# A change to a kernel

A Trainium2 kernel in raw Bass. Each change is traced through the code before it is run; then its result is given, and at the end why.

## The inputs

From the reference program:

~~~python
kernel_name = 'mk_seq_preln_d2_jaxref_r8_3e2ecb'
~~~

The reference program's inputs, by name, type and shape:

~~~text
L0_attn_inputs: float32 [4, 512, 128]
L0_attn_A: float32 [128]
L0_attn_BC: float32 [128, 128]
L0_ffn_wqkv: float32 [2, 128, 1536]
L0_ffn_q_scale: float32 [2, 64]
L0_ffn_k_scale: float32 [2, 64]
L0_ffn_wo: float32 [2, 512, 128]
L0_ffn_ln_g: float32 [2, 128]
L0_ffn_ln_b: float32 [2, 128]
L0_ffn_w1: float32 [2, 128, 682]
L0_ffn_b1: float32 [2, 682]
L0_ffn_w2: float32 [2, 341, 128]
L0_ffn_b2: float32 [2, 128]
L1_attn_Wq: float32 [128, 128]
L1_attn_bq: float32 [128]
L1_attn_Wk: float32 [128, 128]
L1_attn_bk: float32 [128]
L1_attn_Wv: float32 [128, 1024]
L1_attn_bv: float32 [1024]
L1_attn_gamma: float32 [128]
L1_attn_beta: float32 [128]
L1_ffn_gate_w: float32 [128, 32]
L1_ffn_shared_gate_w: float32 [128, 256]
L1_ffn_shared_up_w: float32 [128, 256]
L1_ffn_shared_down_w: float32 [256, 128]
L1_ffn_routed_gate_w: float32 [32, 128, 256]
L1_ffn_routed_up_w: float32 [32, 128, 256]
L1_ffn_routed_down_w: float32 [32, 256, 128]
~~~

## The kernel

This version passes the check below. Parts that the changes do not touch are left out, as marked.

~~~python
import concourse.bass as bass
from concourse import mybir
from contextlib import ExitStack
FP = mybir.dt.float32
BF = mybir.dt.bfloat16
I32 = mybir.dt.int32
U32 = mybir.dt.uint32
ALU = mybir.AluOpType
ACT = mybir.ActivationFunctionType
AX = mybir.AxisListType
P = 128
BATCH, SEQ = 4, 512
TOK = BATCH * SEQ
NT = SEQ // P
TILES = TOK // P
# ... lines 16 to 33 left out
EXP, INTER = 32, 256
IC = INTER // P
SLOT_TILES = TILES + EXP - 1
# ... lines 37 to 53 left out
def build(nc, A, out):
    with ExitStack() as ctx:
# ... lines 56 to 59 left out
        region_a = sb("region_a", [P, EXP * 2 * INTER])
        region_d = sb("region_d", [P, EXP * IC * P + 88])
# ... lines 62 to 74 left out
        ZEROS = 4 * ROW
        zeros = part(region_a, ZEROS)
# ... lines 77 to 90 left out
        xr = sb("xr", [P, TILES, P])
# ... lines 92 to 140 left out
        att = y[1]
        ones_f = sb("ones_f", [P, EXP])
        sel = sb("sel", [P, 2, 2 * (VG + 1)])
        ones_row = hT[1][0:NSH, 320:320 + P // 2].bitcast(BF)
        gate_w = hT[1][:, 384:384 + EXP]
# ... lines 146 to 154 left out
        wgu = region_a[:, :].rearrange("p (e n) -> p e n", e=EXP)
        wd = region_d[:, 0:EXP * IC * P].rearrange("p (e c n) -> p e c n", e=EXP, c=IC)
        rows_m = region_b[:, half_st:half_st + TILES * ROW].rearrange("p (t c) -> p t c", t=TILES)
# ... lines 158 to 161 left out
        consts, tri_f = region_r[:, 768:896 + TILES], region_r[:, 896 + TILES:1024 + TILES]
        tri = region_r[:, 1040:1104].bitcast(BF)
        ones_b = region_r[:, 1104:1168].bitcast(BF)
        slot_id = region_r[:, 1168:1168 + AHEAD].bitcast(U32)
        hot = region_r[:, 1184:1440].bitcast(BF).rearrange("p (t e) -> p t e", t=TILES)
        silu_s = qk_f
        act_s = [region_b[:, at:at + 1024].rearrange("p (c t) -> p c t", c=IC) for at in (5120, 9344)]
        y_g = region_b[:, 0:2048].rearrange("p (t c) -> p t c", t=TILES)
        m1, m2 = region_r[:, 2048:2560], region_r[:, 2560:3072]
        m3 = region_r[0:1, 3072:3072 + (LOOP_TILES + AHEAD) * EXP]
# ... lines 172 to 175 left out
        act_r = [region_r[:, 6400 + i * INTER:6400 + (i + 1) * INTER] for i in range(2)]
        actT = [region_r[:, 6912 + i * INTER:6912 + (i + 1) * INTER] for i in range(2)]
        ys = [region_r[:, 7424 + i * P:7424 + (i + 1) * P] for i in range(AHEAD)]
        warm2 = hT[1][:, 448:449]
        rmax, rev2, esc, score, slot_f = (region_b[:, 8608 + i * TILES:8608 + (i + 1) * TILES] for i in range(5))
        slot_i = region_b[:, 8688:8704].bitcast(U32)
        ntile, incl, base_e = (region_b[:, 8704 + i * EXP:8704 + (i + 1) * EXP] for i in range(3))
        exp_of_f = region_b[0:1, 8800:8800 + LOOP_TILES + AHEAD]
        exp_of = region_b[0:1, 8864:8864 + LOOP_TILES + AHEAD].bitcast(I32)
        xs_dram = nc.dram_tensor("xs_dram", (SLOT_ROWS, ROW), FP).ap()
        y_dram = nc.dram_tensor("y_dram", (AHEAD + TOK, P), FP).ap()
        base_c = region_r[:, 0:NT * 2 * DH].rearrange("p (t z d) -> p t z d", t=NT, z=2)
        base_s = region_r[:, 512:1024].rearrange("p (t z d) -> p t z d", t=NT, z=2)
        scales = region_r[:, 1024:1024 + LAYERS * 4 * DH].rearrange("p (l c z d) -> p l c z d", l=LAYERS, c=2, z=2)
        mask_f = region_r[:, 2048:2048 + 2 * P].rearrange("p (m k) -> p m k", m=2)
        ps = ctx.enter_context(nc.psum_tensor("ps", [P, 8 * BANK], FP))
        def bank(n, width=BANK, of=1):
            return ps[:, n * BANK:n * BANK + width * of]
        S = {n: sem(n) for n in (
            "x_in", "small_in", "warm", "ones_f", "w_in", "tabs", "idn", "zero_p",
            "ln_turn", "norm_turn", "v_turn", "ln_stats", "ln_mv", "ln_eps", "ln_rstd", "ln_out",
            "xnT_mm", "scanned", "bc_mm", "x1", "yT_mm", "hT_lo", "hT_hi",
            "qk_mm", "v_mm", "squared", "ssq", "ssq_c", "length", "root", "newton", "rnormed", "normed", "rot_a", "rot_bb", "rotated",
            "v_sb", "qkT_mm", "qkT_sb", "s_mm", "smax", "diffed", "pT_mm", "exped", "o_mm",
            "o_rec", "o_norm", "oT_mm", "oT_sb", "wo_mm", "y_att", "hs_top", "based_y", "based", "hnT_mm", "hnT_sb",
            "up_mm", "gelued", "acted", "down_mm", "y_out", "stored")}
        v_off_in = [sem(f"v_off_in{s}") for s in range(2)]
        hs_in = [sem(f"hs_in{s}") for s in range(2)]
        T = {n: sem("l1_" + n) for n in (
            "w_in", "wv_in", "wv", "q_bias", "vv", "ones_row", "zero", "ones", "xn_mm", "xn_sb", "qk_mm", "v_mm", "v_sb", "part", "rest", "parts", "stored",
            "d_mm", "mx", "ms_mm", "ms_part", "ms_sb", "f_mm", "ex", "pv", "at_sb", "sel_mm", "rec", "att", "x3")}
# ... lines 207 to 213 stand in the diff
        gathered = [sem(f"moe_gathered{i}") for i in range(BATCH)]
        ys_out = [sem(f"moe_ys_out{i}") for i in range(AHEAD)]
        block = ctx.enter_context(nc.Block())
        def experts(engine, step):
            for r in range(AHEAD):
                step(0, r, False)
            with engine.Fori(1, PASSES - 1) as i:
                for r in range(AHEAD):
                    step(i, r, False)
            for r in range(AHEAD):
                step(PASSES - 1, r, True)
        def l1_steps():
            n = BATCH * 16
            for what, b in (("stat", 0), ("stat", 1), ("apply", 0), ("pre", 0), ("qk", 0), ("split", 0), ("load", 0),
                            ("apply", 1), ("sums", 0), ("val", 0), ("pre", 1), ("stat", 2), ("qk", 1), ("val", 1),
                            ("split", 1), ("load", 1), ("apply", 2), ("pre", 2)):
                yield what, b, 0
            early = {0: (("stat", 3),), 1: (("qk", 2),), 3: (("val", 2), ("apply", 3)), 4: (("split", 2),),
                     5: (("load", 2),), 8: (("pre", 3),), 10: (("qk", 3),), 12: (("split", 3),)}
            late = {17: (("load", 3), ("val", 3)), 50: (("rstat", 0),), 52: (("rapply", 0), ("rstat", 1)),
                    53: (("rpre", 0),), 54: (("rapply", 1), ("rstat", 2)), 55: (("rpre", 1), ("route", 0)),
                    57: (("rapply", 2), ("route", 1)), 58: (("rpre", 2), ("scale", 0)),
                    60: (("route", 2), ("scale", 1)), 62: (("scale", 2),)}
            for m in range(LEAD):
                yield "max", m // 16, m % 16
                if m == 16:
                    yield "shift", 0, 0
                for what, b in early.get(m, ()):
                    yield what, b, 0
            for g in range(n):
                yield "probs", g // 16, g % 16
                m = g + LEAD
                if m < n:
                    yield "max", m // 16, m % 16
                if m % 16 == 0 and 16 < m <= n:
                    yield "shift", m // 16 - 1, 0
                if g % 16 == 1 and g > 16:
                    yield "end", g // 16 - 1, 0
# ... lines 252 to 259 stand in the diff
            return 2 + 2 * (n % 2) if n >= SHARED_EARLY else l1_bank["s_up", n // IC, n % IC]
        l1_bank, turn = {}, 0
        for what, b, i in l1_steps():
            if what in ("pre", "qk", "val", "max", "shift", "probs", "rpre", "route", "s_up"):
                l1_bank[what, b, i] = 2 * (turn % 3)
                turn += 1
        def unit(l, s):
            return 2 * l + s
        def ut(l, s, t):
            return 4 * unit(l, s) + t
        UT = 2 * NT
        NU, NUT = 2 * LAYERS, UT * LAYERS
        NLN = 2 + 2 * LAYERS
        def ln_ffn(l, s):
            return 2 + 2 * l + s
        def norms(it, n):
            return it * NLN + max(n + BATCH, 0) + 1
        def z_pad(v):
            return v[:, :, :, :].rearrange("p t h g -> p (t h g)")
        def xr_tiles(it, s):
            return xr[:, bass.ds(it * (2 * NT) + s * NT, NT), :]
        @block.sync
        def _(sp):
            sp.dma_start(xr[:, :, :], A["x"].rearrange("(t p) c -> p t c", p=P)).then_inc(S["x_in"], 16)
            loads = [(a_col[:, :], A["a"]), (bc_w[:, :], A["bc"]), (base_c, A["tab_c"]), (base_s, A["tab_s"]),
                     (mask_f, A["mask"]), (ln_gb[:, :, :], A["ln_gb"]), (b1[:, :, :, :], A["b1"])]
            for dst, src in loads:
                sp.dma_start(dst, src).then_inc(S["small_in"], 16)
            sp.dma_start(scales, A["scales"].partition_broadcast(P)).then_inc(S["small_in"], 16)
            sp.dma_start(b2[:, :, :], A["b2"].partition_broadcast(P)).then_inc(S["small_in"], 16)
            for l in range(LAYERS):
                sp.dma_start(wqkv[l], A["wqkv"][l, :, :]).then_inc(S["w_in"], 16)
                sp.dma_start(wo[l], A["wo"][l, :, :].rearrange("(c p) n -> p c n", p=P)).then_inc(S["w_in"], 16)
                sp.dma_start(w1[l], A["w1"][l, :, :, :, :]).then_inc(S["w_in"], 16)
                sp.dma_start(w2[l][0:HW], A["w2"][l, :, :, :].rearrange("c p n -> p c n")).then_inc(S["w_in"], 16)
            for dst, src in ((wq, A["wq"]), (wk, A["wk"]), (gb1[:, :], A["gb1"]), (bqk[:, :], A["bqk"]),
                             (sel[:, :, :], A["sel"])):
                sp.dma_start(dst, src).then_inc(T["w_in"], 16)
            sp.wait_ge(M["zeros"], 1)
            n_z = SLOT_ROWS // P * ROW // ZEROS
            sp.dma_start(xs_dram.rearrange("(p r) c -> p (r c)", p=P).rearrange("p (n z) -> p n z", z=ZEROS),
                         zeros.unsqueeze(1).to_broadcast([P, n_z, ZEROS])).then_inc(M["zeroed"], 16)
# ... lines 302 to 317 left out
            def ones_under(k):
                rows = kst[k][KS:KS + NSH, :, :].rearrange("p h (n t) -> p (h n) t", t=P)
                sp.dma_start(rows, ones_row.unsqueeze(1).to_broadcast([NSH, H1 * NT, P])).then_inc(T["ones"], 16)
# ... lines 321 to 323 left out
            sp.dma_start(gate_w, A["gate"]).then_inc(M["w_gate"], 16)
            sp.wait_ge(M["zeroed"], 16)
            gu_chunks = [("gu", 2 * c) for c in range(EXP // 2)]
            chunks = gu_chunks[:14] + [("down", 8 * c) for c in range(4)] + gu_chunks[14:]
            for what, b, i in l1_steps():
                k, g = b % 3, 16 * b + i
                if what == "probs" and g % 3 == 1 and chunks:
# ... lines 331 to 335 left out
                    if kind == "gu":
                        sp.dma_start(wgu[:, e0:e0 + 2, :], A["wgu"][:, e0:e0 + 2, :]).then_inc(M["w_gu"], 16)
                    else:
                        sp.dma_start(wd[:, e0:e0 + 8, :, :], A["wd"][:, e0:e0 + 8, :, :]).then_inc(M["w_d"], 16)
                if what == "probs" and g == 48:
                    sp.wait_ge(T["f_mm"], 48)
                    for dst, src in ((consts, A["consts"]), (tri_f, A["tri"]), (sg, A["sg"]), (su, A["su"]),
                                     (sd, A["sd"].rearrange("(c p) n -> p c n", p=P))):
                        sp.dma_start(dst, src).then_inc(M["w_in"], 16)
# ... lines 345 to 367 left out
            sp.wait_ge(M["scattered"], 16 * TILES)
# ... lines 369 to 397 left out
        def _(pool):
# ... lines 399 to 401 left out
            g.memset(zeros, 0.0).then_inc(M["zeros"], 1)
# ... lines 403 to 409 left out
            def power(it, n):
                pool.wait_ge(S["ln_mv"], norms(it, n + 1))
                g.tensor_tensor(var_eps[n % 2][:, :], mv[n % 2][:, :, 1], eps[:, 0:NT], ALU.add).then_inc(S["ln_eps"], 1)
# ... lines 413 to 424 left out
            with pool.Fori(0, PAIRS) as it:
                for s in range(2):
                    power(it, s)
                for l in range(LAYERS):
# ... lines 429 to 433 left out
                    def refine(u):
                        n = UT * l + u
                        pool.wait_ge(S["root"], after(it, NUT, n + 1))
                        g.tensor_tensor(newton, root, root, ALU.mult).then_inc(S["newton"], 1)
                        pool.wait_ge(S["newton"], after(it, 3 * NUT, 3 * n + 1))
                        g.tensor_tensor(newton, newton, ssum_c[:, :], ALU.mult).then_inc(S["newton"], 1)
                        pool.wait_ge(S["newton"], after(it, 3 * NUT, 3 * n + 2))
                        pool.sem_inc(S["norm_turn"], 1)
                        g.tensor_scalar(newton, newton, -0.5, 1.5, ALU.mult, ALU.add).then_inc(S["newton"], 1)
                        pool.wait_ge(S["newton"], after(it, 3 * NUT, 3 * n + 3))
                        g.tensor_tensor(rnorm[:, :], newton, root, ALU.mult).then_inc(S["rnormed"], 1)
                    def rotate_half(u, half):
# ... lines 446 to 448 left out
                        tab = tab_s[:, l, t, :, half * 32:half * 32 + 32].unsqueeze(2).to_broadcast([P, 2, HEADS, 32])
                        g.tensor_tensor(dst, src, tab, ALU.mult).then_inc(S["rot_bb"], 1)
# ... lines 451 to 462 left out
                    for s in range(2):
# ... lines 464 to 466 left out
                        bb = b2[:, l, :].unsqueeze(1).to_broadcast([P, NT, P])
                        last = g.tensor_tensor(ybase[:, :, :], y[s][:, :, :], bb, ALU.add)
                        if l == LAYERS - 1:
                            last.then_inc(S["based_y"], 1)
                            pool.wait_ge(S["based_y"], after(it, 2, s + 1))
                            last = g.tensor_tensor(ybase[:, :, :], ybase[:, :, :], xr_tiles(it, s), ALU.add)
                        last.then_inc(S["based"], 1)
            pool.wait_ge(S["y_out"], after(PAIRS, NU, 0))
            for what, b, i in l1_steps():
                if what == "stat":
                    n = b
                    pool.wait_ge(S["ln_mv"], norms(PAIRS, n + 1))
                    g.tensor_tensor(var_eps[n % 2][:, :], mv[n % 2][:, :, 1], eps[:, 0:NT], ALU.add).then_inc(T["vv"], 1)
                    pool.wait_ge(T["vv"], 2 * b + 1)
                    g.tensor_tensor(var_eps[n % 2][:, :], var_eps[n % 2][:, :], eps[:, 0:NT], ALU.mult).then_inc(T["vv"], 1)
                    pool.wait_ge(T["vv"], 2 * b + 2)
                    g.tensor_tensor(var_eps[n % 2][:, :], var_eps[n % 2][:, :], mv[n % 2][:, :, 1], ALU.add).then_inc(S["ln_eps"], 1)
                    pool.wait_ge(S["ln_eps"], norms(PAIRS, n + 1))
                    g.tensor_tensor(rstd[n % 2][:, :], var_eps[n % 2][:, :], neg_half[:, 0:NT], ALU.pow).then_inc(S["ln_rstd"], 1)
                if (what, b) == ("stat", 0):
                    g.memset(ones_row, 1.0).then_inc(T["ones_row"], 1)
                    for k in range(3):
                        if k == 2:
                            pool.wait_ge(M["zeroed"], 16)
# ... lines 491 to 494 left out
                if what == "split":
                    for z in range(2):
                        pool.wait_ge(T["part"], 4 * b + z + 1)
                        g.tensor_tensor(qk_f[z], qk_f[z], part_of(z, 0), ALU.subtract).then_inc(T["rest"], 1)
# ... lines 499 to 501 left out
                if what == "rstat":
# ... lines 503 to 505 left out
            pool.wait_ge(M["zeroed"], 16)
            for t in range(TILES):
# ... lines 508 to 531 left out
        def _(a):
# ... lines 533 to 537 left out
            with a.Fori(0, PAIRS) as it:
                for l in range(LAYERS):
# ... lines 540 to 546 left out
                    def heads_sb(u):
                        s, t, n = u // NT, u % NT, UT * l + u
                        a.wait_ge(S["qkT_mm"], after(it, NUT, n + 1))
                        cols = slice(t * P, (t + 1) * P)
                        kcols = slice(WIN + t * P, WIN + (t + 1) * P)
# ... lines 552 to 603 left out
            a.wait_ge(T["w_in"], 5 * 16)
            a.wait_ge(T["q_bias"], 1)
            for what, b, i in l1_steps():
# ... lines 607 to 622 left out
                if what == "split":
                    for z in range(2):
                        a.wait_ge(T["rest"], 2 * b + z + 1)
# ... lines 626 to 635 left out
                if (what, i) == ("probs", 10) or what == "end":
                    hg = int(what == "end")
# ... lines 638 to 641 left out
                if what == "route":
                    a.wait_ge(M["rmax"], b + 1)
                    act_(esc[:, b * NT:(b + 1) * NT], rmax[:, b * NT:(b + 1) * NT], ACT.Exp, scale=-1.0).then_inc(M["esc"], 1)
                if what == "s_up":
                    silu(IC * b + i)
                if what == "rpre":
                    a.wait_ge(M["hT_mm"], b + 1)
                    act_(hT_m[:, b * SEQ:(b + 1) * SEQ], bank(l1_bank[what, b, i]), ACT.Copy).then_inc(M["hT_sb"], 1)
# ... lines 650 to 677 left out
        def _(v):
# ... lines 679 to 693 left out
            def norm_apply(it, n, src, dst):
                v.wait_ge(S["ln_mv"], norms(it, n + 1))
                v.wait_ge(S["ln_rstd"], norms(it, n + 1))
                for t in range(NT):
                    last = d.tensor_scalar(dst[:, t, :], src[:, t, :], mv[n % 2][:, t, 0:1],
                                           rstd[n % 2][:, t:t + 1],
                                           ALU.subtract, ALU.mult)
# ... lines 701 to 711 left out
            def scan(b):
# ... lines 713 to 715 left out
                d.tensor_tensor_scan(hT_scan[b % 2], a_col[:, 0:1].to_broadcast([P, SEQ]), bank(6 + b % 2), 0.0,
                                     ALU.mult, ALU.add).then_inc(S["scanned"], 1)
            def recurrence_out(b):
                v.wait_ge(S["bc_mm"], after(0, 0, b + 1))
                d.tensor_tensor(x_of(b), x_of(b), bank(2 + b % 2).rearrange("p (t c) -> p t c", t=NT),
                                ALU.add).then_inc(S["x1"], 1)
            def tables():
                for m in range(2):
                    d.tensor_copy(mask_b[:, m, :], mask_f[:, m, :])
                for l in range(LAYERS):
                    for z in range(2):
                        d.tensor_tensor(tab_c[:, l, :, z, :], base_c[:, :, z, :],
                                        scales[:, l, 0, z, :].unsqueeze(1).to_broadcast([P, NT, DH]), ALU.mult)
                        last = d.tensor_tensor(tab_s[:, l, :, z, :], base_s[:, :, z, :],
                                               scales[:, l, 1, z, :].unsqueeze(1).to_broadcast([P, NT, DH]), ALU.mult)
# ... lines 731 to 751 left out
            with v.Fori(0, PAIRS) as it:
# ... lines 753 to 756 left out
                for l in range(LAYERS):
# ... lines 758 to 760 left out
                    def squares_sum(u):
                        v.wait_ge(S["squared"], after(it, NUT, UT * l + u + 1))
                        d.tensor_reduce(ssum[:, :], sq.rearrange("p (h d) -> p h d", d=DH), AX.X, ALU.add)\
                         .then_inc(S["ssq"], 1)
                    def normalise(u):
# ... lines 766 to 770 left out
                        d.tensor_tensor(qn[n % 2].rearrange("p (h d) -> p h d", d=DH), qk.rearrange("p (h d) -> p h d", d=DH),
                                        rnorm[:, :].unsqueeze(2).to_broadcast([P, 2 * HEADS, DH]), ALU.mult)\
# ... lines 773 to 778 left out
                    def scale_cos(u):
# ... lines 780 to 782 left out
                        d.tensor_tensor(rot[u % HEADS_LAG].rearrange("p (z h d) -> p z h d", z=2, h=HEADS),
                                        qn[n % 2].rearrange("p (z h d) -> p z h d", z=2, h=HEADS),
                                        tab_c[:, l, t, :, :].unsqueeze(2).to_broadcast([P, 2, HEADS, DH]), ALU.mult)\
                         .then_inc(S["rot_a"], 1)
                    def rotate(u):
# ... lines 788 to 790 left out
                        d.tensor_tensor(rot[u % HEADS_LAG], rot[u % HEADS_LAG], rotb[n % 2], ALU.add).then_inc(S["rotated"], 1)
                    def scores_out(u):
# ... lines 793 to 798 left out
                        d.tensor_tensor(sdiff[n % 2], sc, smx[n % 2][:, :].unsqueeze(2).to_broadcast([P, HEADS, P]),
                                        ALU.subtract).then_inc(S["diffed"], 1)
                    def o_out(u):
# ... lines 802 to 807 left out
                        d.tensor_tensor(o_sb[s][:, t, :].rearrange("p (b h d) -> p b h d", b=2, h=4), ob[:, :, :, 0:DH],
                                        orec[n % 2][:, :, :].unsqueeze(3).to_broadcast([P, 2, 4, DH]), ALU.mult)\
                         .then_inc(S["o_norm"], 1)
                    def y_att(s):
                        v.wait_ge(S["wo_mm"], after(it, NU, unit(l, s) + 1))
                        d.tensor_tensor(y[s][:, :, :], y[s][:, :, :], bank(2 + s).rearrange("p (t c) -> p t c", t=NT),
                                        ALU.add).then_inc(S["y_att"], 1)
# ... lines 815 to 821 left out
                    def gated_l0(m):
# ... lines 823 to 825 left out
                        d.scalar_tensor_tensor(out=act[m // HC][:, m % HC, :], in0=ps[0:HW, b0 * BANK:(b0 + 1) * BANK],
                                               scalar=b1[:, l, 0, m % HC:m % HC + 1], in1=gel[:, :], op0=ALU.add,
                                               op1=ALU.mult).then_inc(S["acted"], 1)
                    def y_out(s):
# ... lines 830 to 832 left out
                        d.tensor_tensor(dst, ybase[:, :, :], bank(2 + s).rearrange("p (t c) -> p t c", t=NT),
                                        ALU.add).then_inc(S["y_out"], 1)
# ... lines 835 to 850 left out
                            scores_out(0)
                        if u + 2 < UT:
                            inverse(u + 2)
                        rotate(u)
                    scores_out(1)
                    for u in range(UT):
                        if u + 2 < UT:
                            scores_out(u + 2)
                        o_out(u)
                    y_att(0)
                    hs_stats(0)
                    y_att(1)
                    norm_apply(it, ln_ffn(l, 0), hs[0], hs[0])
                    hs_stats(1)
                    norm_apply(it, ln_ffn(l, 1), hs[1], hs[1])
                    for m in range(2 * HC):
                        gated_l0(m)
                    y_out(0)
                    y_out(1)
            steps = [0]
            def link(ins):
                steps[0] += 1
                ins.then_inc(M["step"], 1)
                v.wait_ge(M["step"], steps[0])
            def choose(b, at):
                def te(x):
                    return x.rearrange("p (t e) -> p t e", t=NT)
                tiles = slice(b * NT, (b + 1) * NT)
                n, lg = NT * EXP, te(ps[:, at:at + NT * EXP])
                top = rmax[:, tiles]
# ... lines 881 to 886 stand in the diff
                d.tensor_tensor(te(m1[:, 0:n]), lg, top.unsqueeze(2).to_broadcast([P, NT, EXP]), ALU.is_equal)\
                 .then_inc(M["lg_used"], 1)
                v.wait_ge(M["lg_used"], b + 1)
# ... lines 890 to 895 stand in the diff
            def scale_rows(b):
                tiles = slice(b * NT, (b + 1) * NT)
                sc = score[:, tiles]
                v.wait_ge(M["esc"], b + 1)
                link(d.tensor_scalar(sc, esc[:, tiles], 1.0, None, ALU.add))
                link(d.reciprocal(sc, sc))
                v.wait_ge(M["hT_mm"], b + 1)
                d.tensor_copy(rows_m[:, tiles, P:ROW], consts[:, P + b * NT:P + (b + 1) * NT].unsqueeze(2))
                d.tensor_tensor(h_m[:, tiles, :], h_m[:, tiles, :], sc.unsqueeze(2).to_broadcast([P, NT, P]), ALU.mult)\
                 .then_inc(M["scaled"], 1)
            def gate_s(n):
                b, c = n // IC, n % IC
                v.wait_ge(M["silu"], n + 1)
                if b >= 2 and c == 0:
                    v.wait_ge(M["down_mm"], b - 1)
                at = up_banks(n) + 1
                d.tensor_tensor(act_s[b % 2][:, c, :], silu_s[n % 2], bank(at), ALU.mult).then_inc(M["acted"], 1)
            def add_s(b):
                v.wait_ge(M["down_mm"], b + 1)
                xb = xr[:, b * NT:(b + 1) * NT, :]
                d.tensor_tensor(xb, xb, bank(6).rearrange("p (t c) -> p t c", t=NT), ALU.add).then_inc(M["x4s"], 1)
            v.wait_ge(T["w_in"], 5 * 16)
            d.tensor_scalar(bqk[:, 0:1], bqk[:, 0:1], DK ** -0.5, None, ALU.mult).then_inc(T["q_bias"], 1)
            for what, b, i in l1_steps():
                xb = xr[:, b * NT:(b + 1) * NT, :]
                if what == "stat":
                    norm_stats(PAIRS, b, xb)
                if what == "apply":
                    if b:
                        v.wait_ge(T["xn_mm"], b)
                    norm_apply(PAIRS, b, xb, z1)
                if what == "sums":
                    v.wait_ge(T["wv_in"], 32)
                    d.tensor_reduce(wvg, wv_raw.rearrange("p (c j) -> p c j", j=GRP), AX.X, ALU.add)
                    d.tensor_reduce(bvg, bv_raw.rearrange("p (c j) -> p c j", j=GRP), AX.X, ALU.add).then_inc(T["wv"], 1)
                if what == "val":
# ... lines 932 to 935 left out
                    d.tensor_tensor(v1[b % 3][:, :, :, 0:VG], bank(l1_bank[what, b, i]).rearrange("p (t h g) -> p t h g", t=NT, h=H1),
                                    bvg.rearrange("p (h g) -> p h g", h=H1).unsqueeze(1).to_broadcast([P, NT, H1, VG]),
                                    ALU.add).then_inc(T["v_sb"], 1)
# ... lines 939 to 956 left out
                if what == "end":
# ... lines 958 to 962 left out
                    d.tensor_tensor(att[:, :, :].rearrange("p t c -> p (t c)").rearrange("p (b j g) -> p b j g", b=2, j=16),
                                    o[:, :, :, 0:VG], arec[:, :, :].unsqueeze(3).to_broadcast([P, 2, 16, VG]), ALU.mult)\
                     .then_inc(T["att"], 1)
                    v.wait_ge(T["att"], b + 1)
                    xb = xr[:, b * NT:(b + 1) * NT, :]
                    d.tensor_tensor(xb, xb, att[:, :, :], ALU.add).then_inc(T["x3"], 1)
                if what == "rstat":
                    v.wait_ge(T["x3"], b + 1)
                    norm_stats(PAIRS, BATCH + b, xb)
                if what == "rapply":
                    if b == 0:
                        v.wait_ge(T["f_mm"], 32)
                        v.wait_ge(T["xn_mm"], BATCH)
                    norm_apply(PAIRS, BATCH + b, xb, h_m[:, b * NT:(b + 1) * NT, :])
                if what == "s_up":
                    gate_s(IC * b + i)
                if what == "s_down":
                    add_s(b)
                if what == "scale":
                    scale_rows(b)
                if what == "route":
                    v.wait_ge(M["logits"], b + 1)
                    choose(b, l1_bank[what, b, i] * BANK)
            def te(x):
                return x.rearrange("p (t e) -> p t e", t=TILES)
            v.wait_ge(M["rank_mm"], 1)
            cnt = bank(1)[:, 0:EXP]
            link(d.tensor_tensor(m1.rearrange("p (e k) -> p e k", e=EXP), cnt.unsqueeze(2).to_broadcast([P, EXP, TILES]),
                                 consts[:, EXP:EXP + TILES].unsqueeze(1).to_broadcast([P, EXP, TILES]), ALU.is_gt))
            link(d.tensor_reduce(ntile, m1.rearrange("p (e k) -> p e k", e=EXP), AX.X, ALU.add))
# ... lines 993 to 999 stand in the diff
            scale_rows(BATCH - 1)
            for n in range(SHARED_EARLY, SHARED_EARLY + IC):
                gate_s(n)
            add_s(SHARED_EARLY // IC)
            nst = LOOP_TILES + AHEAD
            m3v = m3.rearrange("p (j e) -> p j e", e=EXP)
            link(d.tensor_tensor(m3v, consts[0:1, EXP + TILES:EXP + TILES + nst].unsqueeze(2).to_broadcast([1, nst, EXP]),
                                 incl[0:1, :].unsqueeze(1).to_broadcast([1, nst, EXP]), ALU.is_ge))
            link(d.tensor_reduce(exp_of_f, m3v, AX.X, ALU.add))
            d.tensor_scalar(exp_of, exp_of_f, float(EXP - 1), None, ALU.min).then_inc(M["slots"], 1)
            for b in range(SHARED_EARLY // IC + 1, BATCH):
                for c in range(IC):
                    gate_s(IC * b + c)
                add_s(b)
            def gated(t, j):
                v.wait_ge(M["r_silu"], j + 1)
                if not (isinstance(j, int) and j < 2):
                    v.wait_ge(M["actT_mm"], j - 1)
                d.tensor_tensor(act_r[t % 2], silu_r[t % 2], bank(2 + t % 2)[:, INTER:2 * INTER], ALU.mult)\
                 .then_inc(M["r_act"], 1)
            def dve_step(i, r, last):
                if not last or r + UP < AHEAD:
                    gated(r + UP, i * AHEAD + r + UP)
                v.wait_ge(M["y_mm"], i * AHEAD + r + 1)
                v.wait_ge(M["ids"], i * AHEAD + r + 1)
                d.tensor_copy(ys[r], bank(6 + r % 2)[:, 0:P]).then_inc(M["y_sb"], 1)
            v.sem_inc(M["y_sb"], 2)
            for t in range(UP):
                gated(t, t)
            experts(v, dve_step)
            for b in range(BATCH):
                v.wait_ge(gathered[b], 16)
                xb = xr[:, b * NT:(b + 1) * NT, :]
                d.tensor_tensor(xb, xb, y_g[:, b * NT:(b + 1) * NT, :], ALU.add).then_inc(M["x4"], 1)
        @block.tensor
        def _(pe):
            mm, tr = nc.tensor.matmul, nc.tensor.transpose
# ... lines 1037 to 1044 left out
            def recurrence_mm(b):
# ... lines 1046 to 1048 left out
                for t in range(NT):
                    last = mm(bank(2 + b % 2)[:, t * P:(t + 1) * P], hT_scan[b % 2][:, t * P:(t + 1) * P], bc_w[:, :],
# ... lines 1051 to 1062 left out
            pe.wait_ge(S["w_in"], 8 * 16)
            with pe.Fori(0, PAIRS) as it:
                for l in range(LAYERS):
# ... lines 1066 to 1078 left out
                    def project_qkv(u):
# ... lines 1080 to 1087 left out
                        mm(bank((n % 2) * 2), lhs, wqkv[l][:, 0:INNER], start=True, stop=True)
                        mm(bank((n % 2) * 2 + 1), lhs, wqkv[l][:, INNER:2 * INNER], start=True, stop=True)\
                            .then_inc(S["qk_mm"], 1)
                        pe.wait_ge(S["v_sb"], after(it, NUT, n))
                        mm(bank(4), lhs, wqkv[l][:, 2 * INNER:3 * INNER], start=True, stop=True).then_inc(S["v_mm"], 1)
# ... lines 1093 to 1103 left out
                    def scores(u):
# ... lines 1105 to 1111 left out
                        for b in range(2):
                            bk = (n % 2) * 2 + b
                            mm(bank(bk).rearrange("p (h k) -> p h k", h=4), ident_b[:, :],
                               mask_b[:, 0 if t else 1, :].unsqueeze(1).to_broadcast([P, 4, P]),
                               start=True, stop=True, skip_group_check=True)
                            for w in range(2):
                                for h in range(2):
                                    q0 = t * P + w * WIN
                                    last = mm(ps[w * WIN:(w + 1) * WIN, bk * BANK + h * 256:bk * BANK + (h + 1) * 256],
                                              qT[s][:, 2 * b + h, q0:q0 + WIN], kz[s][:, 2 * b + h, :, q0:q0 + P],
                                              start=False, stop=True, skip_group_check=True)
# ... lines 1123 to 1132 left out
                    def values(u):
# ... lines 1134 to 1140 left out
                        for w in range(2):
                            vals = (v_off if w == 0 else v_al)[s]
                            for h in range(HEADS):
                                c0 = (6 + h // 4) * BANK + (h % 4) * VW
                                last = mm(ps[w * WIN:(w + 1) * WIN, c0:c0 + VW], pts[n % 2][:, h, w * WIN:(w + 1) * WIN],
# ... lines 1146 to 1155 left out
                    def project_o(u):
                        s, t, n = u // NT, u % NT, UT * l + u
                        pe.wait_ge(S["oT_sb"], after(it, NUT, n + 1))
                        for c in range(4):
                            last = mm(bank(2 + s)[:, t * P:(t + 1) * P], oT[n % 2][:, c, :], wo[l][:, c, :],
# ... lines 1161 to 1168 left out
                    def up_l0(m):
# ... lines 1170 to 1175 left out
                        for g in range(2):
                            last = mm(ps[0:HW, (b0 + g) * BANK:(b0 + g + 1) * BANK], w1[l][:, g, c, :], hnT[s],
                                      start=True, stop=True)
                        last.then_inc(S["up_mm"], 1)
                    def down_l0(s):
                        pe.wait_ge(S["acted"], after(it, HC * NU, HC * (unit(l, s) + 1)))
                        for t in range(NT):
                            for c in range(HC):
                                last = mm(bank(2 + s)[:, t * P:(t + 1) * P], act[s][:, c, t * P:(t + 1) * P],
# ... lines 1185 to 1211 left out
                            o_T(u + 2)
                    normed_T(0)
                    for m in range(2 * HC):
                        up_l0(m)
                        if m == HC - 1:
                            normed_T(1)
                    down_l0(0)
                    down_l0(1)
            pe.wait_ge(T["w_in"], 5 * 16)
            ring = [(S["y_out"], after(PAIRS, NU, 0))] * 3
            def pair_of_banks(what, b, i, reader):
                at = l1_bank[what, b, i] // 2
                pe.wait_ge(*ring[at])
                ring[at] = reader
                return 2 * at
            def values1(b, i):
                hg, kt = i // 4, i % 4
                pe.wait_ge(T["ex"], 16 * b + 2 * i + 2)
                if kt == 0:
                    if b:
                        pe.wait_ge(T["att"], b)
                    if i == 0:
                        pe.wait_ge(T["v_sb"], b + 1)
                for h in range(4):
                    last = mm(ps[32 * h:32 * (h + 1), (6 + hg) * BANK:(7 + hg) * BANK],
                              v1[b % 3][:, kt, 4 * hg + h, :], pt[i % 2][:, h, :], start=(kt == 0), stop=(kt == NT - 1),
                              skip_group_check=True)
                last.then_inc(T["pv"], 1)
            def shared_up(n, n0):
                c, b = n % IC, n // IC
# ... lines 1242 to 1247 stand in the diff
                    pe.wait_ge(M["x4s"], b)
                else:
                    pe.wait_ge(T["att"], BATCH)
                for t in range(NT):
                    for c in range(IC):
                        last = mm(bank(6)[:, t * P:(t + 1) * P], act_s[b % 2][:, c, t * P:(t + 1) * P], sd[:, c, :],
                                  start=(c == 0), stop=(c == IC - 1))
                last.then_inc(M["down_mm"], 1)
            for what, b, i in l1_steps():
                k = b % 3
                if what == "s_up":
# ... lines 1259 to 1264 stand in the diff
                    for t in range(NT):
                        last = tr(bank(n0)[:, t * P:(t + 1) * P], z1[:, t, :], ident[:, :])
                    last.then_inc(T["xn_mm"], 1)
                if what == "qk":
                    n0 = pair_of_banks(what, b, i, (T["part"], 4 * b + 2))
                    pe.wait_ge(T["xn_sb"], b + 1)
                    mm(bank(n0), wq, xn1[:, :], start=True, stop=True).then_inc(T["qk_mm"], 1)
                    mm(bank(n0 + 1), wk, xn1[:, :], start=True, stop=True).then_inc(T["qk_mm"], 1)
                if what == "val":
                    n0 = pair_of_banks(what, b, i, (T["v_sb"], b + 1))
                    pe.wait_ge(T["wv"], 1)
                    for t in range(NT):
                        last = mm(bank(n0)[:, t * P:(t + 1) * P], xn1[:, t * P:(t + 1) * P], wvg, start=True, stop=True)
                    last.then_inc(T["v_mm"], 1)
                if what == "max":
                    n0 = pair_of_banks(what, b, i, (T["mx"], 16 * b + i + 1))
                    if i == 0:
                        pe.wait_ge(st_in[k], 16 * 2 * len(RUNS) * (b // 3 + 1))
                    h = i // 2
                    for j in range(2):
                        q0 = ((i % 2) * 2 + j) * P
                        last = mm(bank(n0 + j), qst[k][0:KS, h, q0:q0 + P], kst[k][0:KS, h, :], start=True, stop=True)
                    last.then_inc(T["d_mm"], 1)
                if what == "shift":
                    n0 = pair_of_banks(what, b, i, (T["ms_sb"], b + 1))
                    pe.wait_ge(T["mx"], 16 * (b + 1))
                    tr(ps[0:H1 * NT, n0 * BANK:n0 * BANK + P], mneg[b % 2][:, :], ident[:, :]).then_inc(T["ms_mm"], 1)
                if what == "probs":
                    n0 = pair_of_banks(what, b, i, (T["ex"], 16 * b + i + 1))
                    if i == 0:
# ... lines 1295 to 1297 left out
                    for j in range(2):
                        last = mm(bank(n0 + j), kst[k][0:KS + NSH, h0 + j, kt * P:(kt + 1) * P],
                                  qst[k][0:KS + NSH, h0 + j, :], start=True, stop=True)
                    last.then_inc(T["f_mm"], 1)
                    if i % 2 == 1 and (b or i > 1):
                        values1(*divmod(8 * b + i // 2 - 1, 8))
                if what == "rpre":
                    n0 = pair_of_banks(what, b, i, (M["hT_sb"], b + 1))
                    pe.wait_ge(S["ln_out"], norms(PAIRS, BATCH + b + 1))
                    for t in range(NT):
                        last = tr(bank(n0)[:, t * P:(t + 1) * P], h_m[:, b * NT + t, :], ident[:, :])
                    last.then_inc(M["hT_mm"], 1)
                if what == "route":
                    n0 = pair_of_banks(what, b, i, (M["lg_used"], b + 1))
                    pe.wait_ge(M["w_gate"], 16)
                    pe.wait_ge(M["hT_sb"], b + 1)
                    for t in range(NT):
                        c0 = b * SEQ + t * P
                        last = mm(bank(n0)[:, t * EXP:(t + 1) * EXP], hT_m[:, c0:c0 + P], gate_w, start=True, stop=True)
                    last.then_inc(M["logits"], 1)
                if what == "end":
                    if b == BATCH - 1:
                        values1(b, 7)
                    for hg in range(2):
                        pe.wait_ge(T["at_sb"], 2 * b + hg + 1)
                        cols = at_sb[hg].rearrange("p (r l) -> p r l", l=GRP)
                        for par in range(2):
                            for l in range(GRP):
                                dst = ps[64 * par:64 * par + 64, (6 + hg) * BANK:(6 + hg) * BANK + 16 * (VG + 1)]\
                                    .rearrange("p (j l g) -> p j l g", j=2, l=GRP)[:, :, l, :]
                                last = mm(dst, cols[:, :, l], sel[:, par, :].rearrange("p (j g) -> p j g", j=2),
                                          start=True, stop=True)
                    last.then_inc(T["sel_mm"], 1)
# ... lines 1331 to 1345 stand in the diff
            for b in range(SHARED_EARLY // IC, BATCH):
                for n in range(IC * b, IC * (b + 1)):
                    pe.wait_ge(M["acted"], n - 1)
                    shared_up(n, up_banks(n))
                shared_down(b)
            def tokens_T(t, i):
                pe.wait_ge(xs_in[t % AHEAD], i * 16 + 16 * (t // AHEAD + 1))
                tr(bank(t % 2)[:, 0:P], xs_in_sb[t % AHEAD], ident[:, :]).then_inc(M["xT_mm"], 1)
            def expert_of(t, i):
                return pe.value_load(exp_of[0:1, bass.ds(i * AHEAD + t, 1)], min_val=0, max_val=EXP - 1)
            def gate_up(t, i, e):
                pe.wait_ge(M["xT_sb"], i * AHEAD + t + 1)
                mm(bank(2 + t % 2), xsT[t % 2], wgu[:, bass.ds(e, 1), :].rearrange("p a n -> p (a n)"),
                   start=True, stop=True).then_inc(M["gu_mm"], 1)
            def gated_T(t, i):
                pe.wait_ge(M["r_act"], i * AHEAD + t + 1)
                for c in range(IC):
                    last = tr(bank(4 + t % 2)[:, c * P:(c + 1) * P], act_r[t % 2][:, c * P:(c + 1) * P], ident[:, :])
                last.then_inc(M["actT_mm"], 1)
            def down(t, i, e):
                pe.wait_ge(M["actT_sb"], i * AHEAD + t + 1)
                pe.wait_ge(M["y_sb"], i * AHEAD + t + 1)
                for c in range(IC):
                    last = mm(bank(6 + t % 2)[:, 0:P], actT[t % 2][:, c * P:(c + 1) * P],
                              wd[:, bass.ds(e, 1), c, :].rearrange("p a n -> p (a n)"), start=(c == 0), stop=(c == IC - 1))
                last.then_inc(M["y_mm"], 1)
            held = {}
            def pe_step(i, r, last):
                if r == 0:
                    held.clear()
                if not last or r + UP < AHEAD:
# ... lines 1377 to 1385 left out
            pe.wait_ge(M["w_gu"], 16 * 16)
            pe.wait_ge(M["w_d"], 4 * 16)
# ... lines 1388 to 1412 left out
def routing_constants(np):
    row = np.concatenate([EXP - np.arange(EXP), P * np.arange(TILES), np.arange(P - EXP - TILES)])
    ids = AHEAD + P * np.arange(TILES)[None, :] + np.arange(P)[:, None]
    return np.concatenate([np.broadcast_to(row, (P, P)), ids], 1).astype(np.float32)
def selector(np):
    sel = np.zeros((P, 2, 2, VG + 1), np.float32)
# ... lines 1419 to 1423 left out
def arrays_of(np, i):
# ... lines 1425 to 1444 left out
    return {
# ... lines 1446 to 1460 left out
        "wd": c(np.asarray(i["L1_ffn_routed_down_w"]).reshape(EXP, IC, P, P).transpose(2, 0, 1, 3)),
        "consts": routing_constants(np),
        "tri": c(np.triu(np.ones((P, P), np.float32), 1)),
# ... lines 1464 to 1478 left out
~~~

## The check

Each version is built for the chip and then run in the instruction-level simulator with its race detector on. The run must end, and the outputs must be finite and agree with the reference within bounds. A version can fail by a data race, a semaphore race, a deadlock, NaN or inf, wrong values, a read of memory that it has not written, or a refusal by the build. The simulator fills memory that was never written with NaN and refuses most reads of bytes that still belong to an earlier tile. The race detector takes semaphore waits and drains, with what follows from them, as order. Queue order serves between TensorE's matmuls and transposes, except in the row-tile case below; on another engine it does not order a compute instruction's write after an earlier compute instruction's read, whatever the distance. It also counts as data races, when nothing orders them, two engines on one PSUM bank and 32-partition quadrant, reads included; two matmuls from different row tiles of one tiling mode into one bank and quadrant; and two Pool instructions in which different Q7 cores both read or both write the same 16 partitions, the cores being counted from each operand's start partition. A wait on an engine's compute instruction covers its earlier compute instructions. Most reads of SBUF or PSUM bytes last written under another tensor's name are refused, padding included.

## Change 1, to the kernel above

~~~diff
--- before.py
+++ after.py
@@ -207,7 +207,7 @@
         st_in = [sem(f"l1_st_in{i}") for i in range(3)]
         sh_in = [sem(f"l1_sh_in{i}") for i in range(3)]
         M = {n: sem("moe_" + n) for n in (
-            "zeros", "zeroed", "w_gu", "w_d", "w_in", "w_gate", "lg_used", "tri", "hT_mm", "hT_sb", "logits", "step", "rmax", "esc", "hot",
+            "zeros", "zeroed", "w_gu", "w_d", "w_in", "w_gate", "lg_used", "tri", "hT_mm", "hT_sb", "logits", "step", "rmax", "esc", "hot", "ranked",
             "rank_mm", "slots", "scaled", "up_mm", "silu", "acted", "down_mm", "x4s", "scattered",
             "sp_turn", "pool_turn", "ids", "xT_mm", "xT_sb", "gu_mm", "r_silu", "r_act", "actT_mm", "actT_sb", "y_mm", "y_sb", "x4")}
         xs_in = [sem(f"moe_xs_in{i}") for i in range(AHEAD)]
@@ -252,8 +252,8 @@
                 for what, b in late.get(g, ()):
                     yield what, b, 0
             last = BATCH - 1
-            for step in (("end", last, 0), ("s_up", 0, 0), ("rstat", last, 0), ("s_up", 0, 1), ("rapply", last, 0), ("rpre", last, 0),
-                         ("route", last, 0), ("s_down", 0, 0)):
+            for step in (("end", last, 0), ("s_up", 0, 0), ("rstat", last, 0), ("rank", 0, 0), ("rapply", last, 0),
+                         ("rpre", last, 0), ("s_up", 0, 1), ("route", last, 0), ("s_down", 0, 0)):
                 yield step
         SHARED_EARLY = IC
         def up_banks(n):
@@ -881,6 +881,7 @@
                 if b == 0:
                     v.wait_ge(M["w_in"], 5 * 16)
                     d.memset(ones_b, 1.0)
+                    d.memset(hot[:, TILES - NT:, :], 0.0)
                     d.tensor_copy(tri, tri_f).then_inc(M["tri"], 1)
                 d.tensor_reduce(top, lg, AX.X, ALU.max).then_inc(M["rmax"], 1)
                 v.wait_ge(M["rmax"], b + 1)
@@ -890,6 +891,8 @@
                 link(d.tensor_tensor(te(m2[:, 0:n]), te(m1[:, 0:n]),
                                      consts[:, 0:EXP].unsqueeze(1).to_broadcast([P, NT, EXP]), ALU.mult))
                 link(d.tensor_reduce(rev2[:, tiles], te(m2[:, 0:n]), AX.X, ALU.max))
+                if b == BATCH - 1:
+                    v.wait_ge(M["ranked"], 1)
                 d.tensor_tensor(hot[:, tiles, :], te(m2[:, 0:n]), rev2[:, tiles].unsqueeze(2).to_broadcast([P, NT, EXP]),
                                 ALU.is_equal).then_inc(M["hot"], 1)
                 v.wait_ge(M["hot"], b + 1)
@@ -993,7 +996,7 @@
             link(d.tensor_tensor_scan(incl, ones_f[:, :], ntile, 0.0, ALU.mult, ALU.add))
             link(d.tensor_tensor(base_e, incl, ntile, ALU.subtract))
             link(d.scalar_tensor_tensor(out=te(m1), in0=base_e.unsqueeze(1).to_broadcast([P, TILES, EXP]), scalar=float(P),
-                                        in1=te(bank(0)), op0=ALU.mult, op1=ALU.add))
+                                        in1=te(bank(7)), op0=ALU.mult, op1=ALU.add))
             link(d.tensor_tensor(te(m2), te(m1), hot, ALU.mult))
             link(d.tensor_reduce(slot_f, te(m2), AX.X, ALU.add))
             d.tensor_copy(slot_i, slot_f).then_inc(M["slots"], 1)
@@ -1242,6 +1245,15 @@
                 for z, w in enumerate((sg, su)):
                     last = mm(bank(n0 + z), w[:, c * P:(c + 1) * P], hT_m[:, b * SEQ:(b + 1) * SEQ], start=True, stop=True)
                 last.then_inc(M["up_mm"], 1)
+            def rank(t0, t1):
+                own = slice(t0, t1 if t0 else TILES)
+                mm(bank(7).rearrange("p (t e) -> p t e", e=EXP)[:, own, :], tri, hot[:, own, :], start=(t0 == 0),
+                   stop=True, skip_group_check=True)
+                for t in range(t0, min(t1, TILES - 1)):
+                    last = mm(bank(7)[:, (t + 1) * EXP:].rearrange("p (t e) -> p t e", e=EXP), ones_b,
+                              hot[:, t, :].unsqueeze(1).to_broadcast([P, TILES - 1 - t, EXP]), start=False, stop=True,
+                              skip_group_check=True)
+                last.then_inc(M["ranked"], 1)
             def shared_down(b):
                 pe.wait_ge(M["acted"], IC * (b + 1))
                 if b:
@@ -1259,6 +1271,11 @@
                     shared_up(IC * b + i, pair_of_banks(what, b, i, (M["acted"], IC * b + i + 1)))
                 if what == "s_down":
                     shared_down(b)
+                if what == "rank":
+                    pe.wait_ge(T["att"], BATCH)
+                    pe.wait_ge(M["tri"], 1)
+                    pe.wait_ge(M["hot"], BATCH - 1)
+                    rank(0, TILES - NT)
                 if what == "pre":
                     n0 = pair_of_banks(what, b, i, (T["xn_sb"], b + 1))
                     pe.wait_ge(S["ln_out"], norms(PAIRS, b + 1))
@@ -1331,15 +1348,8 @@
             pe.wait_ge(T["x3"], BATCH)
             pe.wait_ge(M["w_in"], 5 * 16)
             pe.wait_ge(T["ex"], 16 * BATCH)
-            pe.wait_ge(M["tri"], 1)
             pe.wait_ge(M["hot"], BATCH)
-            hot_all = hot.rearrange("p t e -> p (t e)")
-            mm(bank(0), tri, hot_all, start=True, stop=True, skip_group_check=True)
-            for t in range(TILES - 1):
-                rest = TILES - 1 - t
-                mm(bank(0)[:, (t + 1) * EXP:].rearrange("p (t e) -> p t e", e=EXP), ones_b,
-                   hot[:, t, :].unsqueeze(1).to_broadcast([P, rest, EXP]), start=False, stop=True,
-                   skip_group_check=True)
+            rank(TILES - NT, TILES)
             for t in range(TILES):
                 last = mm(bank(1)[:, 0:EXP], ones_b, hot[:, t, :], start=(t == 0), stop=(t == TILES - 1))
             last.then_inc(M["rank_mm"], 1)
~~~

### Trace

1. The hunks in order.
   - A semaphore `M["ranked"]` is added.
   - The tail of `l1_steps` becomes end, s_up 0, rstat, rank, rapply, rpre, s_up 1, route, s_down. This moves `s_up 0,1` behind `rpre` and so renumbers `l1_bank`.
   - `choose(0)` also memsets `hot[:, 12:, :]` (region_r columns 1376:1440).
   - `choose(3)` waits `ranked >= 1` before it writes `hot`.
   - The slot arithmetic reads `bank(7)` in place of `bank(0)`.
   - A PE helper `rank(t0, t1)` accumulates into bank 7.
   - The PE loop calls `rank(0, 12)` after waits on `att`, `tri` and `hot`.
   - After the loop, the old bank 0 block and its `tri` wait give way to `rank(12, 16)`.

2. Semaphore budget. The printed name lists give 62 (S) + 4, 30 (T) + 6, and 37 (M) before the change. That is 139, plus two lists of AHEAD and 4 `gathered`. The Trainium skill gives 256 per NeuronCore, of which some are reserved, so one more name likely fits with a small AHEAD, which counts `ys` tiles of 128 columns from 7424.

3. Bank rotation. The names that take a turn are pre 4, qk 4, val 4, max 64, shift 4, probs 64, rpre 4, route 4 and s_up 2, which is 154 turns. `"rank"` is not in the list and takes none. The last four turns are 150 to 153.
   - Before: s_up0 at bank 0, s_up1 at 2, rpre3 at 4, route3 at 0.
   - After: s_up0 at 0 (150 % 3 = 0), rpre3 at 2, s_up1 at 4, route3 at 0.

   `gate_s` uses `up_banks(n) + 1`, which looks up `l1_bank["s_up", 0, 1]` and so follows to bank 5. Each taker waits `ring[at]` for the previous reader of its pair. Route3 waits `acted >= 1`, left by s_up0.

4. Does the fixed placement after the loop still fit? n=2 writes banks 2 and 3 after `acted >= 1`. Bank 2 was last read by ACT's copy of rpre3, and PE's route3 waited `hT_sb >= 4`. Bank 3 was last a probs bank, covered by `T["ex"] >= 64`. n=3 writes banks 4 and 5, last used by s_up1; the wait is `acted >= 2`, and `gate_s(1)` itself waits for its silu. The counts in bank 1 follow s_up0's use of it, closed by `acted >= 1` in the ring. All closed.

5. Can the new order block? Per engine:
   - DVE: end3, gate_s(0), rstat3, rapply3, gate_s(1), choose(3), add_s(0).
   - PE: end3, s_up0, rank, rpre3, s_up1, route3, s_down.
   - ACT: end3, silu(0), copy of rpre3, silu(1), esc3.

   PE's rank needs `att >= 4` (DVE end3), `tri >= 1` (choose(0), at g=55) and `hot >= 3` (choose(2), at g=60); all precede it on DVE with no need for rank. DVE's rapply3 does not wait for rank. rpre3 needs ln_out of rapply3, and ACT's copy needs rpre3. silu(1) needs s_up1 on PE, behind rpre3, whose ring wait is an earlier probs read by ACT. gate_s(1) needs silu(1). choose(3) needs `logits >= 4` and `ranked >= 1`, both issued on PE before s_down. s_down needs `acted >= 2`, from gate_s(1). No cycle. The other loops test names, and the printed ones do nothing at `"rank"`.

6. The ranking arithmetic. In `rank(0, 12)`, `own = slice(0, 16)`, since `t1 if t0 else TILES` with t0=0 yields 16. `tri` times all 16 tiles goes to 512 columns with `start=True`. Then t = 0..11 adds `ones_b` times `hot[t]` to tiles t+1..15: for t=0 columns 32:512, for t=11 columns 384:512. In `rank(12, 16)`, `own = slice(12, 16)`, `start=False`, columns 384:512; then t = 12, 13, 14 (`min(16, 15)`). The sum over both calls has the old terms, provided the tail of `hot` was zero in the first. Shapes agree, [P, 16, 32] and [P, 4, 32] on both sides, and the t=14 case is [P, 1, 32].

7. Does the accumulation survive the gap? The Trainium skill says `first_mm` clears the written bits of its own 2 KiB bank on the quadrants written, and a matmul without it adds where bits are set. The first call sets all 512 columns on four quadrants. Between the calls PE writes ring banks 0, 2, 4 and 5 (rpre3, s_up1, route3) and bank 6 (s_down). `values1` and end3, the other users of bank 7, come earlier. The group in bank 7 is intact, and DVE writes nothing there.

8. Is bank 7 free at the first call? DVE reads it as `o` in end3, with the reciprocal before; both precede `T["att"]` reaching 4. ACT's copies to `at_sb` precede the selector matmuls that overwrite the bank, since PE waits `at_sb`. `pe.wait_ge(T["att"], BATCH)` closes it.

9. The memset of the `hot` tail. Is anything still using 1376:1440 at choose(0)? The owner lines of some region_r pieces are left out. In the same choose(0), under the same `w_in` wait, the passing code writes ones_b at 1104:1168, hot tile 0 at 1184:1248 bytes-equivalent, and m1 and m2 from 2048. Correction: a tile of 32 bf16 is 16 fp32 columns, so a batch is 64 columns; tiles 0..3 are 1184:1248 and the tail is 1376:1440, as in step 1. The tail lies between written ranges; w_in comes after `f_mm >= 48`. No printed buffer lies alone in those columns except the old `scales`, whose use ended with the tables. No conflict shows, though the staging layout is unseen.

10. Does PE see the zeros, and can choose(3) overwrite them early? The memset precedes the `tri` copy on DVE, so `tri >= 1` covers it and ones_b. choose(3) waits `ranked >= 1`, attached to the last matmul of the first call, so the read of the tail is over. Its write follows the memset through the waits on `rmax` and `lg_used`, later DVE instructions. PE's second call waits `hot >= 4`. Could `ranked >= 1` be met by the second increment? That one needs `hot >= 4`, issued behind the wait, so no.

11. The reading side. DVE reads `te(bank(7))` after `rank_mm >= 1`, which PE posts after the counts, behind `rank(12, 16)`; the Trainium skill says matmuls complete in program order. While DVE reads bank 7, PE works in banks 2 to 5. The next writer of bank 7 is `down(1)`, which waits `y_sb >= 2`; DVE adds `sem_inc(y_sb, 2)` only after the `link` wait on that read. `te` is the redefined one with t=TILES at that point. Only one tensor input is in PSUM; the other is region_b.

12. The moved s_up1 reads `hT_m[:, 0:512]`, sg and su, already read by s_up0, while ACT writes columns 1536:2048. `act_s[0]`'s second half at 5632:6144 is merely written later, still before s_down's `acted >= 2`. The removed `tri` wait now stands before the first call on PE.

13. Weighing. No fault follows from a printed line. The riskiest access is the last batch's overwrite of the zeroed `hot` tail, closed by `v.wait_ge(M["ranked"], 1)`; next is the longer life of bank 7, closed by the `att` wait and the `y_sb` turn. The residual doubt is the early memset against unseen staging layout. The forecast is a pass.

Verdict before the run: it passes the check (chance of passing: 89 in 100).

### Result

The version passed the check.

## Why change 1 passed

A near version failed with a data race:

~~~text
RaceCondition: Single-core race (core 0)
WRITE(xs_dram) without proper synchronization with prior op WRITE(xs_dram) that updates moe_scattered to 32, but this WRITE only waited on moe_scattered >= 0. Both are SDMA packets (numbered per (queue, engine) ring, over the whole run, in the order their producers registered them): prior is packet #1 on SWDGE queue 0 (qPoolDynamic) engine 15; current is packet #2 on SWDGE queue 0 (qPoolDynamic) engine 2: different SDMA engines of one queue, and nothing but a waited semaphore orders packets across engines. Remedy: wait the earlier DMA's semaphore before issuing the later one, or keep every pac [cut]
[cut]
~~~

From that version to this one (the hunks that bear on the fault; one other is left out):

~~~diff
--- before.py
+++ after.py
@@ -882,4 +882,5 @@
                     v.wait_ge(M["w_in"], 5 * 16)
                     d.memset(ones_b, 1.0)
+                    d.memset(hot[:, TILES - NT:, :], 0.0)
                     d.tensor_copy(tri, tri_f).then_inc(M["tri"], 1)
                 d.tensor_reduce(top, lg, AX.X, ALU.max).then_inc(M["rmax"], 1)
@@ -891,4 +892,6 @@
                                      consts[:, 0:EXP].unsqueeze(1).to_broadcast([P, NT, EXP]), ALU.mult))
                 link(d.tensor_reduce(rev2[:, tiles], te(m2[:, 0:n]), AX.X, ALU.max))
+                if b == BATCH - 1:
+                    v.wait_ge(M["ranked"], 1)
                 d.tensor_tensor(hot[:, tiles, :], te(m2[:, 0:n]), rev2[:, tiles].unsqueeze(2).to_broadcast([P, NT, EXP]),
                                 ALU.is_equal).then_inc(M["hot"], 1)
@@ -1244,12 +1247,12 @@
                 last.then_inc(M["up_mm"], 1)
             def rank(t0, t1):
-                own = bank(7)[:, t0 * EXP:t1 * EXP].rearrange("p (t e) -> p t e", e=EXP)
-                mm(own, tri, hot[:, t0:t1, :], start=(t0 == 0), stop=True, skip_group_check=True)
-                for t in range(t0, t1):
-                    for a, b, new in ((t + 1, t1, False), (t1, TILES, t == 0)):
-                        if a < b:
-                            mm(bank(7)[:, a * EXP:b * EXP].rearrange("p (t e) -> p t e", e=EXP), ones_b,
-                               hot[:, t, :].unsqueeze(1).to_broadcast([P, b - a, EXP]), start=new, stop=True,
-                               skip_group_check=True)
+                own = slice(t0, t1 if t0 else TILES)
+                mm(bank(7).rearrange("p (t e) -> p t e", e=EXP)[:, own, :], tri, hot[:, own, :], start=(t0 == 0),
+                   stop=True, skip_group_check=True)
+                for t in range(t0, min(t1, TILES - 1)):
+                    last = mm(bank(7)[:, (t + 1) * EXP:].rearrange("p (t e) -> p t e", e=EXP), ones_b,
+                              hot[:, t, :].unsqueeze(1).to_broadcast([P, TILES - 1 - t, EXP]), start=False, stop=True,
+                              skip_group_check=True)
+                last.then_inc(M["ranked"], 1)
             def shared_down(b):
                 pe.wait_ge(M["acted"], IC * (b + 1))
~~~

The fragile place is bank 7's accumulation state. `mm(bank(7)...[:, own, :], tri, ..., start=(t0 == 0))` is the only `start=True`. It comes first and, with `own = slice(0, 16)`, covers all 512 columns. Every later matmul has `start=False`. `d.memset(hot[:, TILES - NT:, :], 0.0)` makes the tail's first contribution zero, and `v.wait_ge(M["ranked"], 1)` keeps `choose(3)` off it until it is read.

The near version starts only columns 0:384. At t=0 it adds to tiles 1 to 11, then issues tiles 12 to 15 with `start=new`, where `new` is `t == 0`. The deciding rule is the Trainium skill's PSUM page: `first_mm` clears the written bits of the whole 2 KiB bank on the quadrants written. The t=1 matmul therefore overwrites columns 64:384, so tiles 2 to 11 lose both the `tri` term and tile 0's counts.

Without `tri`, tokens of one tile and one expert share a rank, and ranks also repeat earlier ones. Two scatters then write one row. That fits the message: two unordered writes of `xs_dram`, the current one having waited only `moe_scattered >= 0`. The message names neither rows nor tiles, so the colliding pair is likely, not shown. The scatters are unordered and are safe only while slots are distinct.

On a chip. No chip run of this version is shown, and a pass in the simulator leaves that open.

The trace in hindsight. The forecast was right. Steps 6 and 7 decided it: one `start=True` over the full bank, and bits that survive until the second call. Step 9 first says "hot tile 0 at 1184:1248". Tile 0 is 1184:1200, and that range holds tiles 0 to 3, as the step's own correction gives. The 139 semaphores, 154 turns and columns 1376:1440 recount. Step 8's reciprocal and Step 9's staging rest on left-out lines. The run settles, for the simulator, Step 9's doubt about the early memset. The trace did not link wrong ranks to unordered scatters.

To carry over. When an accumulation that is opened with the start flag (rather than on PSUM memset to 0.0) in one PSUM bank, on the same quadrants, is split into several calls or column ranges whose sums are open together, check that just one first matmul carries the start flag and that it precedes every partial sum. Where ranks choose scatter rows, a lost sum can appear as a write race.
